# A change to a kernel

A Trainium2 kernel in raw Bass for eight cores. Each change is traced through the code before it is run; then its result is given, and at the end why.

## The inputs

The reference program's inputs, by name, type and shape, before any split over the cores:

~~~text
x: float32 [2, 1024, 256]
cond_1024: float32 [2, 256]
L0_cond_W: float32 [512, 512]
L0_cond_W_b: float32 [512]
L0_cond_U: float32 [512, 256]
L0_cond_U_b: float32 [256]
L0_attn_Wq: float32 [1024, 128]
L0_attn_Wk: float32 [256, 128]
L0_attn_Wv: float32 [256, 128]
L0_attn_Wo: float32 [256, 1024]
L0_attn_q_phase_angle: float32 [16]
L0_attn_alibi_log_slopes: float32 [16]
L0_cond2_W1: float32 [256, 256]
L0_cond2_b1: float32 [256]
L0_cond2_W2: float32 [256, 256]
L0_cond2_b2: float32 [256]
L0_ffn_Wg: float32 [8, 256]
L0_ffn_bg: float32 [8]
L0_ffn_W1: float32 [8, 64, 256]
L0_ffn_W2: float32 [8, 256, 64]
~~~

## The kernel

This version passes the check below. Parts that the changes do not touch are left out, as marked.

~~~python
from contextlib import ExitStack
import concourse.bass as bass
import numpy as np
from concourse import mybir
F32 = mybir.dt.float32
F16 = mybir.dt.float16
U32 = mybir.dt.uint32
I32 = mybir.dt.int32
ACT = mybir.ActivationFunctionType
ALU = mybir.AluOpType
AX = mybir.AxisListType
P = 128
B, T, D = 2, 1024, 256
CORES = 8
STRIPES = CORES // B
ROWS = T // STRIPES
KT = D // P
G3 = 3 * D
GT = G3 // P
WSCALE = 64.0
# ... lines 21 to 28 stand in the diff
IC = INNER // P
NB = T // P
KEY_CHUNKS = P // STEPS
QW = P // STRIPES
HALF_T = T // 2
SCORE_SCALE = HD ** -0.5
POS_SCALE = 16.0
# ... lines 36 to 42 left out
EXPERTS, RANK = 8, 64
ER = EXPERTS * RANK
MT = ER // P
QB = ROWS // P
FFN_SCALE = 2.0
# ... lines 48 to 50 left out
def build(nc, ins, out):
    with ExitStack() as ctx:
        def sb(name, shape, dt=F32):
            return ctx.enter_context(nc.sbuf_tensor(name, shape, dt))
        kept = Kept()
        kept.ident = sb("ident", [P, P])
        kept.ident16 = sb("ident16", [P, P], F16)
        kept.big_ident, kept.ident_by_key = sb("big_ident", [P, P], F16), sb("ident_by_key", [P, P], F16)
        kept.hist_hi, kept.hist_lo = (sb(name, [P, KT, NB, STEPS, KEY_CHUNKS], F16) for name in ("hist_hi", "hist_lo"))
        kept.stripe_is = sb("stripe_is", [P, STRIPES])
        kept.x_rows = sb("x_rows", [P, KT, ROWS])
        kept.wq_hi, kept.wq_lo = sb("wq_hi", [P, INNER], F16), sb("wq_lo", [P, INNER], F16)
        kept.wkv_hi, kept.wkv_lo = sb("wkv_hi", [P, 2, GROUPS * HD], F16), sb("wkv_lo", [P, 2, GROUPS * HD], F16)
        kept.woT_hi, kept.woT_lo = sb("woT_hi", [P, IC, D], F16), sb("woT_lo", [P, IC, D], F16)
        kept.w1_hi, kept.w1_lo = sb("w1_hi", [P, KT, ER], F16), sb("w1_lo", [P, KT, ER], F16)
        kept.wg_hi, kept.wg_lo = sb("wg_hi", [P, KT, EXPERTS], F16), sb("wg_lo", [P, KT, EXPERTS], F16)
        kept.w2T_hi, kept.w2T_lo = sb("w2T_hi", [P, MT, D], F16), sb("w2T_lo", [P, MT, D], F16)
        kept.bg_wide = sb("bg_wide", [P, EXPERTS])
        kept.gate = sb("gate", [P, KT])
        kept.spread = sb("spread", [64, ER], F16)
        kept.expert_no = sb("expert_no", [P, EXPERTS])
        kept.mask_q = sb("mask_q", [P, P], F16)
        kept.mask_k = sb("mask_k", [P, QW], F16)
        kept.wo_raw, kept.w1_raw, kept.w2_raw = sb("wo_raw", [P, IC, D]), sb("w1_raw", [P, KT, ER]), sb("w2_raw", [P, MT, D])
        kept.wg_raw = sb("wg_raw", [P, KT, EXPERTS])
        kept.select = sb("select", [P, STRIPES, P], F16)
        kept.q_a = sb("q_a", [P, GROUPS, NB, REP, QW], F16)
        kept.k_a = sb("k_a", [P, GROUPS, T], F16)
        kept.v_hi, kept.v_lo = sb("v_hi", [P, NB, GROUPS, 2 * HD], F16), sb("v_lo", [P, NB, GROUPS, 2 * HD], F16)
# ... lines 80 to 83 left out
def gru_phase(nc, ctx, sems, ins, kept):
    def sb(name, shape, dt=F32):
        return ctx.enter_context(nc.sbuf_tensor(name, shape, dt))
    def sem(name):
        return sems.enter_context(nc.semaphore(name))
    w_hi, w_lo = sb("w_hi", [P, 2 * KT, G3], F16), sb("w_lo", [P, 2 * KT, G3], F16)
    bias = sb("bias", [P, GT])
    scaled_bias = sb("scaled_bias", [P, GT])
# ... lines 92 to 98 stand in the diff
    t32, t_hi, t_lo = sb("t32", wide), sb("t_hi", wide, F16), sb("t_lo", wide, F16)
# ... lines 100 to 127 stand in the diff
    x_in = [sem(f"x_in{c}") for c in range(2)]
    w_in = [[sem(f"w_in{n}_{part}") for part in ("W", "U")] for n in range(2)]
    angle_in, slope_in, small_in, bias_in, h0_in, wq_in, tables_in, stripe_in, rest_in, cond_in, late_in, ident_in, keys_in = (
        sem(name) for name in ("angle_in", "slope_in", "small_in", "bias_in", "h0_in", "wq_in", "tables_in", "stripe_in", "rest_in", "cond_in", "late_in", "ident_in", "keys_in"))
    warm_set, bias_set = sem("warm_set"), sem("bias_set")
    x_hi_set, x_split = [sem(f"x_hi_set{c}") for c in range(2)], sem("x_split")
    w_hi_set, w_split = sem("w_hi_set"), sem("w_split")
    xp_sums, xp_hi_set, xp_split = sem("xp_sums"), sem("xp_hi_set"), sem("xp_split")
    angles_set, sines_set, prepared, rotated = sem("angles_set"), sem("sines_set"), sem("prepared"), sem("rotated")
    slope_exp_set, part_hi_set = sem("slope_exp_set"), sem("part_hi_set")
    layer_sums, layer_act, layer_h = sem("layer_sums"), sem("layer_act"), sem("layer_h")
    start_set = sem("start_set")
    t_hi_set, t_lo_set, uh_hi_set, uh_lo_set = sem("t_hi_set"), sem("t_lo_set"), sem("uh_hi_set"), sem("uh_lo_set")
    rh_hi_set, rh_lo_set = sem("rh_hi_set"), sem("rh_lo_set")
    r_sum, u_sum, c_sum_set = sem("r_sum"), sem("u_sum"), sem("c_sum_set")
    r_set, u_set, c_set = sem("r_set"), sem("u_set"), sem("c_set")
    rh32_set, uh32_set, t32_set, h32_set = sem("rh32_set"), sem("uh32_set"), sem("t32_set"), sem("h32_set")
# ... lines 145 to 150 stand in the diff
    HALF_STEPS, HALF_CHUNKS = STEPS // 2, CHUNKS // 2
    R, U, C = 0, 1, 2
    LAYER_AT = 3
    early = [(wkv_raw[:, n, :], kept.wkv_hi[:, n, :], kept.wkv_lo[:, n, :]) for n in range(2)]
    for n in range(2):
        half, cols = slice(HEADS // 2 * n, HEADS // 2 * (n + 1)), slice(512 * n, 512 * (n + 1))
        early += [(wq_turned[:, half, :, :].rearrange("p h d x -> p (h d x)"), kept.wq_hi[:, cols], kept.wq_lo[:, cols])]
    TURNED = 2
    late = [(kept.wg_raw[:, :, :], kept.wg_hi[:, :, :])]
    late += [(kept.w1_raw[:, k, :], kept.w1_hi[:, k, :]) for k in range(KT)]
    late += [(kept.wo_raw[:, c:c + 2, :], kept.woT_hi[:, c:c + 2, :]) for c in range(0, IC, 2)]
    late += [(kept.w2_raw[:, c:c + 2, :], kept.w2T_hi[:, c:c + 2, :]) for c in range(0, MT, 2)]
    def in_blocks(state):
        return state.rearrange("p k (b j) -> p k b j", j=KEY_CHUNKS)
    def by_head(a, n):
# ... lines 166 to 171 stand in the diff
        more = engine.value_load(unsettled[0:1, 0:1], min_val=0, max_val=P)
        with engine.If(more > 0):
            with engine.Fori(0, 2 * CHUNKS):
                again = engine.value_load(unsettled[0:1, 0:1], min_val=0, max_val=P)
                with engine.If(again > 0):
                    one_pass()
                    engine.wait_ge(verdict[name], 1)
                    engine.sem_inc(verdict[name], -1)
# ... lines 180 to 184 left out
    def _(sp):
# ... lines 186 to 221 left out
    def _(pool):
        G = nc.gpsimd
        done = 0
        def step(op):
            nonlocal done
            op.then_inc(prepared, 1)
            done += 1
            pool.wait_ge(prepared, done)
# ... lines 230 to 232 left out
        for part in TURN:
# ... lines 234 to 268 left out
        def slopes():
# ... lines 270 to 272 left out
            rest, part = slope_rest[64:67, :], slope_part[64:67, :, :]
# ... lines 274 to 281 left out
            for j in range(HEADS // 2):
                g, first = divmod(2 * j, REP)
# ... lines 284 to 291 left out
        for j, (raw, hi, lo) in enumerate(early):
            pool.wait_ge(part_hi_set, j + 1)
            step(G.tensor_tensor(lo, raw, hi, ALU.subtract))
        pool.wait_ge(layer_act, 1)
        G.tensor_tensor(c_h[:, :], c_sum[:, :], c_sig[:, :], ALU.mult).then_inc(layer_h, 1)
        pool.wait_ge(layer_act, 2)
        step(G.tensor_scalar(kept.gate[:, :], kept.gate[:, :], 1.0, None, ALU.add))
        def history():
            for q in range(STEPS):
# ... lines 301 to 307 stand in the diff
        A = nc.scalar.activation
        act.dma_start(bias[:, :], ins["gru_bias"]).then_inc(bias_in, 16)
        act.dma_start(slope[64:67, :], ins["log_slope"].broadcast_to((3, HEADS))).then_inc(slope_in, 16)
        for name, at, part_in in zip(("W", "U"), W_PARTS, w_in[0]):
            act.dma_start(w_raw[:, 0:KT, at], ins[name][0:KT * P, :].rearrange("(k p) n -> p k n", p=P)).then_inc(part_in, 16)
        act.dma_start(h0T[:, :], ins["cond"]).then_inc(h0_in, 16)
        def weights_high(n, part):
            at = W_PARTS[part]
# ... lines 316 to 355 left out
        def layer(n, to):
# ... lines 357 to 359 left out
            for m in range(KT):
                if n == 0:
                    A(c_sum[:, m:m + 1], side_bank[:, m:m + 1], ACT.Identity, bias=c_bias[:, n, m:m + 1])
                last = A(to[:, m:m + 1], side_bank[:, m:m + 1], ACT.Sigmoid, bias=c_bias[:, n, m:m + 1])
            last.then_inc(layer_act, 1)
        def keep(q):
            act.wait_ge(h32_set, q + 1)
            A(kept.hist_hi[:, :, :, q, :], in_blocks(h32[q % 2][:, :, :]), ACT.Copy).then_inc(hist_hi_set, 1)
        def from_zero(l):
            act.wait_ge(u_sum, 1)
# ... lines 370 to 376 stand in the diff
            for q in range(cold, count):
                l = first + q
                act.wait_ge(r_sum, q + 1 - cold)
                A(r_gate[:, :, :], sums(r_bank, l), ACT.Sigmoid, scale=1 / WSCALE).then_inc(r_set, 1)
                act.wait_ge(u_sum, q + 1)
                A(u_not[q % 2][:, :, :], sums(u_bank, l), ACT.Sigmoid, scale=-1 / WSCALE)
                A(u_gate[q % 3][:, :, :], sums(u_bank, l), ACT.Sigmoid, scale=1 / WSCALE).then_inc(u_set, 1)
                act.wait_ge(c_sum_set, q + 1)
# ... lines 385 to 407 stand in the diff
        V = nc.vector
        def weights_low(n, part):
            at = W_PARTS[part]
            for k in range(KT * n, KT * (n + 1)):
                dve.wait_ge(w_hi_set, 2 * KT * n + KT * part + k % KT + 1)
                V.scalar_tensor_tensor(out=w_lo[:, k, at], in0=w_raw[:, k, at], scalar=WSCALE, in1=w_hi[:, k, at],
                                       op0=ALU.mult, op1=ALU.subtract).then_inc(w_split, 1)
# ... lines 415 to 441 left out
        def warm_up():
            last = WARM - 1
# ... lines 444 to 446 left out
            for q in range(1, WARM):
                before = h32[(q - 1) % 2][:, :, :]
# ... lines 449 to 460 left out
                V.tensor_tensor(t32[:, :, :], cand, u_not[q % 2][:, :, :], ALU.mult).then_inc(t32_set, 1)
                dve.wait_ge(uh32_set, q)
                dve.wait_ge(t32_set, q)
                if q < last:
                    V.tensor_tensor(h32[q % 2][:, :, :], t32[:, :, :], uh32[:, :, :], ALU.add).then_inc(h32_set, 1)
            V.tensor_tensor(t_hi[:, :, 1:CHUNKS], t32[:, :, 0:CHUNKS - 1], uh32[:, :, 0:CHUNKS - 1], ALU.add).then_inc(t_hi_set, 1)
            V.tensor_tensor(starts[0][:, :, 1:CHUNKS], t32[:, :, 0:CHUNKS - 1], uh32[:, :, 0:CHUNKS - 1], ALU.add).then_inc(start_set, 1)
            dve.sem_inc(c_set, -WARM)
# ... lines 469 to 475 stand in the diff
                if q:
                    dve.wait_ge(h32_set, q)
                dve.wait_ge(r_set, q + 1)
                V.tensor_tensor(rh_hi[:, :, :], r_gate[:, :, :], before, ALU.mult).then_inc(rh_hi_set, 1)
                if precise:
                    V.tensor_tensor(rh32[:, :, :], r_gate[:, :, :], before, ALU.mult).then_inc(rh32_set, 1)
                    dve.wait_ge(rh32_set, q + 1)
                    V.tensor_tensor(rh_lo[:, :, :], rh32[:, :, :], rh_hi[:, :, :], ALU.subtract).then_inc(rh_lo_set, 1)
                dve.wait_ge(u_set, q + 1)
                if q < last:
                    V.tensor_tensor(uh_hi[:, :, :], u_gate[q % 3][:, :, :], before, ALU.mult).then_inc(uh_hi_set, 1)
                V.tensor_tensor(uh32[:, :, :], u_gate[q % 3][:, :, :], before, ALU.mult).then_inc(uh32_set, 1)
                if precise and q < last:
                    dve.wait_ge(uh32_set, q + 1)
                    V.tensor_tensor(uh_lo[:, :, :], uh32[:, :, :], uh_hi[:, :, :], ALU.subtract).then_inc(uh_lo_set, 1)
                dve.wait_ge(c_set, q + 1)
                not_u = u_not[q % 2][:, :, :]
                if q < last:
                    V.tensor_tensor(t_hi[:, :, :], cand, not_u, ALU.mult).then_inc(t_hi_set, 1)
                V.tensor_tensor(t32[:, :, :], cand, not_u, ALU.mult).then_inc(t32_set, 1)
                dve.wait_ge(uh32_set, q + 1)
                dve.wait_ge(t32_set, q + 1)
                if precise and q < last:
# ... lines 499 to 504 stand in the diff
                        dve.wait_ge(decay_set, q - 1)
                    V.tensor_tensor(decay[:, :, :], decay[:, :, :] if q > 1 else u_gate[0][:, :, :], u_gate[q % 3][:, :, :], ALU.mult).then_inc(decay_set, 1)
            dve.wait_ge(h32_set, STEPS)
        def take_off(precise):
            for counted_up in (r_set, u_set, c_set, h32_set, uh32_set, t32_set):
                dve.sem_inc(counted_up, -STEPS)
            if precise:
# ... lines 512 to 518 stand in the diff
            dve.wait_ge(moved, moves + 1)
# ... lines 520 to 545 stand in the diff
            dve.wait_ge(verdict["dve"], 1)
            for name in ("pe", "act", "pool"):
                dve.sem_inc(verdict[name], 1)
# ... lines 549 to 554 stand in the diff
            dve.wait_ge(compared, 1)
            V.tensor_copy(t_hi[:, :, :], starts[-1][:, :, :]).then_inc(compared, 1)
            dve.wait_ge(compared, 2)
            dve.sem_inc(compared, -2)
            V.tensor_tensor(t_lo[:, :, :], starts[-1][:, :, :], t_hi[:, :, :], ALU.subtract).then_inc(t_lo_set, 1)
# ... lines 560 to 570 stand in the diff
        MM = nc.tensor.matmul
        def keep_warm(count):
            for _ in range(count):
                MM(banks[0][0:HD, 0:GROUPS * HD], kept.v_hi[:, 0, 0, HD:2 * HD], kept.v_hi[:, 0, :, HD:2 * HD], start=True, stop=True)
        pe.wait_ge(warm_set, 1)
        pe.wait_ge(x_in[0], 16)
        keep_warm(36)
# ... lines 578 to 591 left out
        pe.wait_ge(w_split, 4 * KT)
        pe.wait_ge(ident_in, 32)
        pe.wait_ge(xp_split, len(units))
        def input_parts(quad, inputs):
            for g, bank in enumerate((r_bank, u_bank, c_bank)):
                for m in range(KT):
# ... lines 598 to 610 stand in the diff
            for n in range(count):
                MM(dst[:, n % KT, :], w_hi[:, KT, g * D:g * D + P], zeros[:, :], start=False, stop=True, skip_group_check=True)
        def take(work, count):
            for _, _mm in zip(range(count), work):
                pass
# ... lines 616 to 628 stand in the diff
                    ahead = input_parts(l // QUAD + 1, inputs) if l + QUAD < STEPS else iter(())
                if q > cold:
                    pe.wait_ge(uh_hi_set, q - cold)
                    products(r_bank, l, R, uh_hi, both)
                    products(u_bank, l, U, uh_hi, both)
                    if precise:
                        pe.wait_ge(uh_lo_set, q)
# ... lines 636 to 658 left out
                take(ahead, share - share // 2)
                take(beside, 1)
            pe.sem_inc(t_hi_set, cold - count)
            pe.sem_inc(rh_hi_set, cold - count)
            pe.sem_inc(uh_hi_set, 1 + cold - count)
            if precise:
# ... lines 665 to 670 stand in the diff
            for n, (w, rhs) in enumerate(((c1T, h0T), (c2T, c_h))):
                if n == 0:
                    pe.wait_ge(cond_in, COND)
                    pe.wait_ge(h0_in, 16)
                else:
                    yield
# ... lines 677 to 684 left out
        def check():
            pe.wait_ge(counted, 1)
            pe.sem_inc(counted, -1)
            MM(side_bank[0:1, 0:1], apart[:, :], ones[:, :], start=True, stop=True).then_inc(verdict["dve"], 1)
        def last_pass():
            one_pass(True)
            check()
# ... lines 692 to 699 stand in the diff
        until_settled(pe, "pe", last_pass)
def attention_phase(nc, ctx, sems, out, kept):
    def sb(name, shape, dt=F32):
        return ctx.enter_context(nc.sbuf_tensor(name, shape, dt))
    def sem(name):
        return sems.enter_context(nc.semaphore(f"att_{name}"))
    ident, ident16, big_ident, ident_by_key = kept.ident, kept.ident16, kept.big_ident, kept.ident_by_key
    q_a, k_a, v_hi, v_lo = kept.q_a, kept.k_a, kept.v_hi, kept.v_lo
    q_b, k_b = sb("q_b", [P, GROUPS, NB, REP, QW], F16), sb("k_b", [P, GROUPS, T], F16)
    hist_hi, hist_lo = kept.hist_hi, kept.hist_lo
# ... lines 710 to 718 left out
    share = [sb(f"share{i}", [P, 2, P]) for i in range(2)]
# ... lines 720 to 726 left out
    first, second, either, lead, weight = (sb(name, [P, QB, EXPERTS]) for name in ("first", "second", "either", "lead", "weight"))
# ... lines 728 to 733 left out
    banks = [ctx.enter_context(nc.psum_tensor(f"att_bank{i}", [P, 512], F32)) for i in range(8)]
# ... lines 735 to 754 left out
    HALF_NB = NB // 2
# ... lines 756 to 762 left out
    SIDE_BANK = [4, 5, 6, 7, 5, 6, 7, 6, 7, 6, 7, 4]
# ... lines 764 to 773 left out
    beside = [[] for _ in tiles]
    before_tiles = [("max", i) for i in range(HALF_NB)] + [("row", 0)]
    for n, count in enumerate((3, 3, 2, 0, 1, 1, 2, 1, 1, 1, 1, 1, 1, 2) + (1,) * PER_GROUP * (GROUPS - 2)):
        done = HALF_NB + sum(op == "max" for ops in beside for op, _ in ops)
# ... lines 778 to 784 left out
    def max_width(i):
        _, qb, c = maxima[i]
        return min(HALF_T, P * (qb + 1 - HALF_NB * c))
    def first_block(t):
        _, half, kb = tiles[t]
# ... lines 790 to 799 left out
    def _(sp):
# ... lines 801 to 805 left out
    def _(pool):
        G = nc.gpsimd
# ... lines 808 to 832 left out
        for _ in late:
            pass
    @block.scalar
    def _(act):
        A = nc.scalar.activation
        A(table_out[:, :], ident[:, 0:1], ACT.Exp)
        def side_high(j):
            kind, n, c = sides[j]
            bank = banks[SIDE_BANK[j]]
            act.wait_ge(side_sums, j + 1)
            if kind == "v":
                A(v_hi[:, 2 * n:2 * n + 2, :, 0:HD], bank[:, :].rearrange("p (a g d) -> p a g d", a=2, g=GROUPS), ACT.Copy,
                  scale=1 / WSCALE).then_inc(side_hi, 1)
            else:
                for e in range(2):
# ... lines 848 to 850 left out
                    else:
                        A(q_a[0:HD, n, :, e:REP:2, :], rows.rearrange("p (b a i) -> p b a i", a=2, b=NB), ACT.Copy,
                          scale=1 / WSCALE).then_inc(side_hi, 1)
# ... lines 854 to 912 left out
    def _(dve):
        V = nc.vector
# ... lines 915 to 918 left out
        def side_low(j):
            kind, n, c = sides[j]
            bank = banks[SIDE_BANK[j]]
            at = slice(HALF_T * c, HALF_T * (c + 1))
            for e in range(PARTS[kind]):
                dve.wait_ge(side_hi, parts_before[j] + e + 1)
                if kind == "v":
                    to, of, high = v_lo[:, 2 * n:2 * n + 2, :, 0:HD], bank[:, :].rearrange("p (a g d) -> p a g d", a=2, g=GROUPS), v_hi[:, 2 * n:2 * n + 2, :, 0:HD]
                elif kind == "k":
                    to, of, high = k_b[0:HD, 2 * n + e, at], bank[HD * e:HD * (e + 1), :], k_a[0:HD, 2 * n + e, at]
                else:
                    to, of, high = (q_b[HD:P, n, :, e:REP:2, :],
# ... lines 931 to 950 left out
        def take(ops):
            for op, i in ops:
                if op == "max":
                    maximum(i)
                    if i + 1 in max_before:
                        peaks(max_before.index(i + 1) - 1)
        def normalize(g, half, steps=range(4)):
# ... lines 958 to 1006 left out
        V.scalar_tensor_tensor(out=logits[:, :, :], in0=l_bank[:, 0:QB * EXPERTS].rearrange("p (q e) -> p q e", q=QB), scalar=1 / WSCALE,
                               in1=kept.bg_wide[:, :].rearrange("p (a e) -> p a e", a=1).broadcast_to((P, QB, EXPERTS)),
                               op0=ALU.mult, op1=ALU.add).then_inc(router, 1)
        dve.wait_ge(router, 1)
        for q in range(QB):
            last = V.max(top[:, q, :], logits[:, q, :])
# ... lines 1013 to 1015 left out
        for q in range(QB):
            last = V.max_index(top_no[:, q, :], top[:, q, :], logits[:, q, :])
# ... lines 1018 to 1021 left out
        for q in range(QB):
            for n, to in enumerate((first, second)):
                last = V.tensor_scalar(to[:, q, :], kept.expert_no[:, :], top_no32[:, q, n:n + 1], FFN_SCALE / 2, ALU.is_equal, ALU.mult)
# ... lines 1025 to 1030 left out
        for to, done in ((weight_split16[:, :, 0:EXPERTS], weight_hi_set), (weight, weight_hi_set)):
# ... lines 1032 to 1052 left out
        MM, turn = nc.tensor.matmul, nc.tensor.transpose
# ... lines 1054 to 1159 left out
        def take(ops):
            for op, i in ops:
                (maximum if op == "max" else row)(i)
        def keep_warm(count, bank=s_bank[1]):
# ... lines 1164 to 1233 left out
    key_rows = np.zeros((P - HD, T), np.float16)
    key_rows[0:3] = POS_SCALE * np.arange(T)
    key_rows[32] = PEAK_SCALE
# ... lines 1237 to 1265 left out
    for core in range(CORES):
# ... lines 1267 to 1271 left out
    for core in range(CORES):
# ... lines 1273 to 1275 left out
~~~

## The check

Each version is built for the chip and then run in the instruction-level simulator with its race detector on. The run must end, and the outputs must be finite and agree with the reference within bounds. A version can fail by a data race, a semaphore race, a deadlock, NaN or inf, wrong values, a read of memory that it has not written, or a refusal by the build. The simulator fills memory that was never written with NaN and refuses most reads of bytes that still belong to an earlier tile.

## Change 1, to the kernel above

~~~diff
--- before.py
+++ after.py
@@ -21,8 +21,10 @@
 STEPS = 16
 CHUNKS = T // STEPS
 QUAD = 4
-WARM = 4
+WARM = 8
 AGREE = 2.0 ** -18
+SMALL = 2.0 ** -7
+UP = 1024.0
 HEADS, GROUPS, HD = 16, 4, 64
 REP = HEADS // GROUPS
 INNER = HEADS * HD
@@ -92,7 +94,7 @@
     h0T = sb("h0T", [P, KT])
     xp_hi, xp_lo = sb("xp_hi", [P, GT, STEPS, CHUNKS], F16), sb("xp_lo", [P, GT, STEPS, CHUNKS], F16)
     wide = [P, KT, CHUNKS]
-    starts = [sb(f"start{i}", wide) for i in range(4)]
+    starts = [sb(f"start{i}", wide) for i in range(3)]
     h32 = [sb(f"h32_{i}", wide) for i in range(2)]
     rh32, rh_hi, rh_lo = sb("rh32", wide), sb("rh_hi", wide, F16), sb("rh_lo", wide, F16)
     uh32, uh_hi, uh_lo = sb("uh32", wide), sb("uh_hi", wide, F16), sb("uh_lo", wide, F16)
@@ -100,28 +102,44 @@
     r_gate = sb("r_gate", wide)
     u_gate, u_not = [sb(f"u_gate{i}", wide) for i in range(3)], [sb(f"u_not{i}", wide) for i in range(2)]
     zeros = sb("zeros", [P, CHUNKS], F16)
+    path = sb("path", [P, KT, STEPS + 1, CHUNKS], F16)
+    off = sb("off", wide, F16)
+    off_r, off_rh, off_u, off_z, off_c = (sb(name, wide, F16) for name in ("off_r", "off_rh", "off_u", "off_z", "off_c"))
+    gap, ahead_of = sb("gap", wide), sb("ahead_of", wide)
+    off_sq = sb("off_sq", wide)
     decay, miss, move = sb("decay", wide), sb("miss", wide), sb("move", wide)
-    miss_sq = sb("miss_sq", [P, KT, CHUNKS - 1])
+    miss_sq = sb("miss_sq", [P, 2, KT, CHUNKS])
     worst = sb("worst", [P, 1])
     apart = sb("apart", [P, 1])
     ones = sb("ones", [P, 1])
     unsettled = sb("unsettled", [1, 1], I32)
     table_out = sb("table_out", [P, 1])
-    angle, whole_turns = sb("angle", [P, HEADS]), sb("whole_turns", [P, HEADS])
-    sin, half_sin, cos = sb("sin", [P, HEADS]), sb("half_sin", [P, HEADS]), sb("cos", [P, HEADS])
-    slope, slope_rest = sb("slope", [P, HEADS]), sb("slope_rest", [P, HEADS])
-    slope_part = sb("slope_part", [P, 3, HEADS], F16)
-    wq_raw = sb("wq_raw", [P, HEADS, HD // 2, 2])
-    wq_turned = sb("wq_turned", [P, HEADS, HD // 2, 2])
-    even, odd = sb("even", [P, HEADS // 2, HD // 2]), sb("odd", [P, HEADS // 2, HD // 2])
-    key_rows, ident_in_time, mask_q_in_time = sb("key_rows", [P, T], F16), sb("ident_in_time", [P, P], F16), sb("mask_q_in_time", [P, P], F16)
-    wkv_raw = sb("wkv_raw", [P, 2, GROUPS * HD])
-    c_bias = sb("c_bias", [P, 2, KT])
-    c_sum, c_sig, c_h = sb("c_sum", [P, KT]), sb("c_sig", [P, KT]), sb("c_h", [P, KT])
-    xT = sb("xT", [P, KT, T])
-    xT_hi, xT_lo = sb("xT_hi", [P, KT, STEPS, CHUNKS], F16), sb("xT_lo", [P, KT, STEPS, CHUNKS], F16)
-    w_raw = sb("w_raw", [P, 2 * KT, G3])
-    c1T, c2T = sb("c1T", [P, KT, D]), sb("c2T", [P, KT, D])
+    beginning = ExitStack()
+    def early_sb(name, shape, dt=F32):
+        return beginning.enter_context(nc.sbuf_tensor(name, shape, dt))
+    angle, whole_turns = early_sb("angle", [P, HEADS]), early_sb("whole_turns", [P, HEADS])
+    sin, half_sin, cos = early_sb("sin", [P, HEADS]), early_sb("half_sin", [P, HEADS]), early_sb("cos", [P, HEADS])
+    slope, slope_rest = early_sb("slope", [P, HEADS]), early_sb("slope_rest", [P, HEADS])
+    slope_part = early_sb("slope_part", [P, 3, HEADS], F16)
+    wq_raw = early_sb("wq_raw", [P, HEADS, HD // 2, 2])
+    wq_turned = early_sb("wq_turned", [P, HEADS, HD // 2, 2])
+    even, odd = early_sb("even", [P, HEADS // 2, HD // 2]), early_sb("odd", [P, HEADS // 2, HD // 2])
+    key_rows, ident_in_time, mask_q_in_time = early_sb("key_rows", [P, T], F16), early_sb("ident_in_time", [P, P], F16), early_sb("mask_q_in_time", [P, P], F16)
+    wkv_raw = early_sb("wkv_raw", [P, 2, GROUPS * HD])
+    c_bias = early_sb("c_bias", [P, 2, KT])
+    c_sum, c_sig, c_h = early_sb("c_sum", [P, KT]), early_sb("c_sig", [P, KT]), early_sb("c_h", [P, KT])
+    xT = early_sb("xT", [P, KT, T])
+    xT_hi, xT_lo = early_sb("xT_hi", [P, KT, STEPS, CHUNKS], F16), early_sb("xT_lo", [P, KT, STEPS, CHUNKS], F16)
+    w_raw = early_sb("w_raw", [P, 2 * KT, G3])
+    c1T, c2T = early_sb("c1T", [P, KT, D]), early_sb("c2T", [P, KT, D])
+    beginning.close()
+    steps_wide, four = [P, KT, STEPS, CHUNKS], [P, KT, QUAD, CHUNKS]
+    r_at, u_at, c_at = sb("r_at", steps_wide), sb("u_at", steps_wide), sb("c_at", steps_wide)
+    u_not_at, c_sq_at, rh_hi_at = sb("u_not_at", steps_wide, F16), sb("c_sq_at", steps_wide, F16), sb("rh_hi_at", steps_wide, F16)
+    by_r, by_u, by_c = sb("by_r", steps_wide, F16), sb("by_u", steps_wide, F16), sb("by_c", steps_wide, F16)
+    rest_up = sb("rest_up", [P, KT, STEPS + 1, CHUNKS], F16)
+    rh_at, rh_lo_at = [sb(f"rh_at{i}", four) for i in range(2)], [sb(f"rh_lo_at{i}", four, F16) for i in range(2)]
+    less_c, more_c, u_less, rest = sb("less_c", four), sb("more_c", four), sb("u_less", four), [sb(f"rest{i}", four) for i in range(2)]
     banks = [ctx.enter_context(nc.psum_tensor(f"gru_bank{i}", [P, 512], F32)) for i in range(8)]
     r_bank, u_bank, c_bank, cand_bank, side_bank = banks[0:2], banks[2:4], banks[4:6], banks[6], banks[7]
     cand = cand_bank[:, 0:KT * CHUNKS].rearrange("p (k j) -> p k j", k=KT)
@@ -145,6 +163,15 @@
     decay_set = sem("decay_set")
     hist_hi_set, hist_lo_set = sem("hist_hi_set"), sem("hist_lo_set")
     moved, compared, counted = sem("moved"), sem("compared"), sem("counted")
+    path_set, ends_set = sem("path_set"), sem("ends_set")
+    r4_sum, u4_sum, c4_sum, r4_set, u4_set, c4_set, c_sq_set = (sem(name) for name in (
+        "r4_sum", "u4_sum", "c4_sum", "r4_set", "u4_set", "c4_set", "c_sq_set"))
+    rh4_set, rh4_hi_set, rh4_lo_set, less_set, more_set, u_less_set, rest_set, rest_up_set, by_set = (sem(name) for name in (
+        "rh4_set", "rh4_hi_set", "rh4_lo_set", "less_set", "more_set", "u_less_set", "rest_set", "rest_up_set", "by_set"))
+    off_start_set, off_sum, off_r_sum, off_u_sum, off_c_sum = (sem(name) for name in (
+        "off_start_set", "off_sum", "off_r_sum", "off_u_sum", "off_c_sum"))
+    off_set, off_r_set, off_rh_set, off_u_set, off_z_set, off_c_set, off_kept, off_seen = (sem(name) for name in (
+        "off_set", "off_r_set", "off_rh_set", "off_u_set", "off_z_set", "off_c_set", "off_kept", "off_seen"))
     verdict = {name: sem(f"verdict_{name}") for name in ("pe", "act", "dve", "pool")}
     W_PARTS = (slice(0, 2 * D), slice(2 * D, G3))
     units = [(c, m) for c in range(2) for m in range(GT)]
@@ -166,6 +193,14 @@
         return a.rearrange("p (h a) -> p h a", a=1).broadcast_to((a.shape[0], a.shape[1], n))
     def sums(bank, l):
         return bank[(l // QUAD) % 2][:, :].rearrange("p (m q j) -> p m q j", m=KT, q=QUAD)[:, :, l % QUAD, :]
+    off_bank = [cand_bank, side_bank]
+    def off_at(n):
+        return off_bank[n % 2][:, :].rearrange("p (s k j) -> p s k j", s=4, k=KT)[:, n // 2 % 4, :, :]
+    def quad(a, n):
+        return a[:, :, QUAD * n:QUAD * (n + 1), :]
+    def four_sums(bank, n):
+        return bank[n % 2][:, :].rearrange("p (k q j) -> p k q j", k=KT, q=QUAD)
+    QUADS = STEPS // QUAD
     def until_settled(engine, name, one_pass):
         engine.wait_ge(verdict[name], 1)
         engine.sem_inc(verdict[name], -1)
@@ -301,7 +336,24 @@
                 pool.wait_ge(hist_hi_set, q + 1)
                 G.tensor_tensor(kept.hist_lo[:, :, :, q, :], in_blocks(h32[q % 2][:, :, :]), kept.hist_hi[:, :, :, q, :], ALU.subtract).then_inc(hist_lo_set, 1)
             pool.sem_inc(hist_hi_set, -STEPS)
-        history()
+        def history_from_path():
+            pool.wait_ge(path_set, 1 + STEPS)
+            pool.wait_ge(off_r_set, 1)
+            step(G.memset(miss_sq[:, :, :, :], 0.0))
+            for q in range(STEPS):
+                last = G.tensor_copy(kept.hist_hi[:, :, :, q, :], in_blocks(path[:, :, q + 1, :]))
+            step(last)
+        def sizes():
+            pool.wait_ge(off_start_set, 2)
+            step(G.tensor_scalar(off_sq[:, :, :], rest_up[:, :, 0, :], 1 / UP, None, ALU.mult))
+            step(G.tensor_tensor(miss_sq[:, 1, :, :], off_sq[:, :, :], off_sq[:, :, :], ALU.mult))
+            for q in range(STEPS - 1):
+                pool.wait_ge(off_kept, q + 1)
+                step(G.tensor_tensor(in_blocks(off_sq[:, :, :]), kept.hist_lo[:, :, :, q, :], kept.hist_lo[:, :, :, q, :], ALU.mult))
+                step(G.tensor_tensor(miss_sq[:, 1, :, :], miss_sq[:, 1, :, :], off_sq[:, :, :], ALU.add))
+            pool.sem_inc(off_seen, 1)
+        history_from_path()
+        sizes()
         until_settled(pool, "pool", history)
     @block.scalar
     def _(act):
@@ -370,7 +422,37 @@
             A(u_not[0][:, :, :], sums(u_bank, l), ACT.Sigmoid, scale=-1 / WSCALE)
             act.wait_ge(c_sum_set, 1)
             A(cand, sums(c_bank, l), ACT.Tanh, scale=1 / WSCALE).then_inc(c_set, 1)
-        def one_pass(first=0, beside=None, layers=None, kept_too=False):
+        def keep_path(q):
+            act.wait_ge(h32_set, q + 1)
+            A(path[:, :, q + 1, :], h32[q % 2][:, :, :], ACT.Copy).then_inc(path_set, 1)
+        def evaluate():
+            for n in range(QUADS + 2):
+                if n < QUADS:
+                    act.wait_ge(r4_sum, n + 1)
+                    A(quad(r_at, n), four_sums(r_bank, n), ACT.Sigmoid, scale=1 / WSCALE).then_inc(r4_set, 1)
+                    act.wait_ge(u4_sum, n + 1)
+                    A(quad(u_not_at, n), four_sums(u_bank, n), ACT.Sigmoid, scale=-1 / WSCALE)
+                    A(quad(u_at, n), four_sums(u_bank, n), ACT.Sigmoid, scale=1 / WSCALE).then_inc(u4_set, 1)
+                    act.wait_ge(rh4_set, n + 1)
+                    A(quad(rh_hi_at, n), rh_at[n % 2][:, :, :, :], ACT.Copy).then_inc(rh4_hi_set, 1)
+                if 1 <= n <= QUADS:
+                    act.wait_ge(c4_sum, n)
+                    A(quad(c_at, n - 1), four_sums(c_bank, n - 1), ACT.Tanh, scale=1 / WSCALE).then_inc(c4_set, 1)
+                    act.wait_ge(c4_set, n)
+                    A(quad(c_sq_at, n - 1), quad(c_at, n - 1), ACT.Square).then_inc(c_sq_set, 1)
+                if n >= 2:
+                    act.wait_ge(rest_set, n - 1)
+                    first = QUAD * (n - 2) + 1
+                    A(rest_up[:, :, first:first + QUAD, :], rest[n % 2][:, :, :, :], ACT.Copy, scale=UP).then_inc(rest_up_set, 1)
+        def linear_pass(number):
+            before = (STEPS + 1) * number
+            for l in range(STEPS + 1):
+                act.wait_ge(off_sum, before + l + 1)
+                if l < STEPS:
+                    A(off[:, :, :], off_at(l), ACT.Copy).then_inc(off_set, 1)
+                if number and l:
+                    A(kept.hist_lo[:, :, :, l - 1, :], in_blocks(off_at(l)), ACT.Copy, scale=1 / UP).then_inc(off_kept, 1)
+        def one_pass(first=0, beside=None, layers=None, kept_too=False, path_too=False):
             count, cold = STEPS - first, int(first > 0)
             if cold:
                 from_zero(first)
@@ -385,23 +467,28 @@
                 A(cand, sums(c_bank, l), ACT.Tanh, scale=1 / WSCALE).then_inc(c_set, 1)
                 if kept_too and q:
                     keep(q - 1)
+                if path_too and q:
+                    keep_path(q - 1)
                 if beside is not None:
                     next(beside, None)
                 if layers and q in layers:
                     layer(*layers[q])
             if kept_too:
                 keep(count - 1)
+            if path_too:
+                keep_path(count - 1)
             act.sem_inc(r_sum, cold - count)
             for counted_up in (u_sum, c_sum_set):
                 act.sem_inc(counted_up, -count)
         work = preparation()
         one_pass(STEPS - WARM, work)
         one_pass(0, work)
-        one_pass(0, work, {LAYER_AT + 5: (0, c_sig), LAYER_AT + 10: (1, kept.gate)})
-        one_pass(0, work)
+        one_pass(0, work, {LAYER_AT + 5: (0, c_sig), LAYER_AT + 10: (1, kept.gate)}, path_too=True)
+        evaluate()
         for _ in work:
             pass
-        one_pass(kept_too=True)
+        for number in range(2):
+            linear_pass(number)
         until_settled(act, "act", lambda: one_pass(kept_too=True))
     @block.vector
     def _(dve):
@@ -469,7 +556,83 @@
             for counted_up in (r_set, u_set, uh32_set, t32_set, h32_set):
                 dve.sem_inc(counted_up, 1 - WARM)
             dve.wait_ge(start_set, 2)
-        def steps(start, precise, with_decay=True, kept_too=False):
+        def evaluate():
+            for n in range(QUADS + 1):
+                if n < QUADS:
+                    dve.wait_ge(r4_set, n + 1)
+                    V.tensor_tensor(rh_at[n % 2][:, :, :, :], quad(r_at, n), quad(path, n), ALU.mult).then_inc(rh4_set, 1)
+                if n:
+                    m, after = n - 1, path[:, :, QUAD * (n - 1) + 1:QUAD * n + 1, :]
+                    dve.wait_ge(c4_set, n)
+                    if m:
+                        dve.wait_ge(by_set, 3 * m)
+                    V.tensor_tensor(less_c[:, :, :, :], quad(path, m), quad(c_at, m), ALU.subtract).then_inc(less_set, 1)
+                    V.tensor_tensor(more_c[:, :, :, :], quad(c_at, m), after, ALU.subtract).then_inc(more_set, 1)
+                if n < QUADS:
+                    dve.wait_ge(rh4_hi_set, n + 1)
+                    V.tensor_tensor(rh_lo_at[n % 2][:, :, :, :], rh_at[n % 2][:, :, :, :], quad(rh_hi_at, n), ALU.subtract).then_inc(rh4_lo_set, 1)
+                if n:
+                    dve.wait_ge(less_set, n)
+                    V.tensor_tensor(u_less[:, :, :, :], quad(u_at, m), less_c[:, :, :, :], ALU.mult).then_inc(u_less_set, 1)
+                    dve.wait_ge(c_sq_set, n)
+                    V.scalar_tensor_tensor(out=quad(by_c, m), in0=quad(c_sq_at, m), scalar=1.0, in1=quad(u_not_at, m), op0=ALU.subtract, op1=ALU.mult).then_inc(by_set, 1)
+                    dve.wait_ge(more_set, n)
+                    dve.wait_ge(u_less_set, n)
+                    if m >= 2:
+                        dve.wait_ge(rest_up_set, m - 1)
+                    V.tensor_tensor(rest[m % 2][:, :, :, :], u_less[:, :, :, :], more_c[:, :, :, :], ALU.add).then_inc(rest_set, 1)
+                    V.scalar_tensor_tensor(out=quad(by_u, m), in0=quad(u_at, m), scalar=1.0, in1=u_less[:, :, :, :], op0=ALU.subtract, op1=ALU.mult).then_inc(by_set, 1)
+                if n < QUADS:
+                    dve.wait_ge(rh4_set, n + 1)
+                    V.scalar_tensor_tensor(out=quad(by_r, n), in0=quad(r_at, n), scalar=1.0, in1=rh_at[n % 2][:, :, :, :], op0=ALU.subtract, op1=ALU.mult).then_inc(by_set, 1)
+        def linear_pass(number):
+            done = STEPS * number
+            for l in range(STEPS):
+                d = off_at(l)
+                dve.wait_ge(off_sum, (STEPS + 1) * number + l + 1)
+                V.scalar_tensor_tensor(out=off_r[:, :, :], in0=d, scalar=-1.0, in1=r_at[:, :, l, :], op0=ALU.mult, op1=ALU.mult).then_inc(off_r_set, 1)
+                dve.wait_ge(off_r_sum, done + l + 1)
+                V.scalar_tensor_tensor(out=off_rh[:, :, :], in0=sums(r_bank, l), scalar=1 / WSCALE, in1=by_r[:, :, l, :], op0=ALU.mult, op1=ALU.mult).then_inc(off_rh_set, 1)
+                V.tensor_tensor(off_u[:, :, :], d, u_at[:, :, l, :], ALU.mult).then_inc(off_u_set, 1)
+                dve.wait_ge(off_u_sum, done + l + 1)
+                V.scalar_tensor_tensor(out=off_z[:, :, :], in0=sums(u_bank, l), scalar=-1 / WSCALE, in1=by_u[:, :, l, :], op0=ALU.mult, op1=ALU.mult).then_inc(off_z_set, 1)
+                dve.wait_ge(off_c_sum, done + l + 1)
+                V.scalar_tensor_tensor(out=off_c[:, :, :], in0=sums(c_bank, l), scalar=1 / WSCALE, in1=by_c[:, :, l, :], op0=ALU.mult, op1=ALU.mult).then_inc(off_c_set, 1)
+            dve.wait_ge(off_sum, (STEPS + 1) * (number + 1))
+        def off_start(now):
+            V.tensor_tensor(t32[:, :, :], now[:, :, :], path[:, :, 0, :], ALU.subtract).then_inc(moved, 1)
+            dve.wait_ge(path_set, 1 + STEPS)
+            V.tensor_tensor(gap[:, :, 0:CHUNKS - 1], path[:, :, STEPS, 0:CHUNKS - 1], path[:, :, 0, 1:CHUNKS], ALU.subtract).then_inc(moved, 1)
+            dve.wait_ge(moved, moves + 1)
+            V.tensor_scalar(rest_up[:, :, 0, :], t32[:, :, :], UP, None, ALU.mult).then_inc(off_start_set, 1)
+        def aim(number):
+            dve.wait_ge(off_start_set, number + 1)
+            V.scalar_tensor_tensor(out=ahead_of[:, :, 0:CHUNKS - 1], in0=gap[:, :, 0:CHUNKS - 1], scalar=-UP, in1=rest_up[:, :, 0, 1:CHUNKS],
+                                   op0=ALU.mult, op1=ALU.add).then_inc(moved, 1)
+        def correct_off():
+            nonlocal moves
+            V.tensor_tensor(miss[:, :, 0:CHUNKS - 1], off_at(STEPS)[:, :, 0:CHUNKS - 1], ahead_of[:, :, 0:CHUNKS - 1], ALU.subtract).then_inc(moved, 1)
+            dve.wait_ge(moved, moves + 1)
+            for k in range(KT):
+                V.tensor_tensor_scan(move[:, k, 1:CHUNKS], decay[:, k, 0:CHUNKS - 1], miss[:, k, 0:CHUNKS - 1], 0.0, ALU.mult, ALU.add).then_inc(moved, 1)
+            moves += 1 + KT
+            dve.wait_ge(moved, moves)
+            V.tensor_tensor(rest_up[:, :, 0, :], rest_up[:, :, 0, :], move[:, :, :], ALU.add).then_inc(off_start_set, 1)
+        def compare_off():
+            ratio = (SMALL / (AGREE * UP)) ** 2
+            V.tensor_tensor(miss[:, :, 0:CHUNKS - 1], off_at(STEPS)[:, :, 0:CHUNKS - 1], ahead_of[:, :, 0:CHUNKS - 1], ALU.subtract).then_inc(compared, 1)
+            dve.wait_ge(compared, 1)
+            dve.wait_ge(off_seen, 1)
+            V.scalar_tensor_tensor(out=miss_sq[:, 0, :, 0:CHUNKS - 1], in0=miss[:, :, 0:CHUNKS - 1], scalar=ratio, in1=miss[:, :, 0:CHUNKS - 1],
+                                   op0=ALU.mult, op1=ALU.mult).then_inc(compared, 1)
+            dve.wait_ge(compared, 2)
+            V.tensor_reduce(worst[:, :], miss_sq[:, :, :, :].rearrange("p a k j -> p (a k j)"), AX.X, ALU.max).then_inc(compared, 1)
+            dve.wait_ge(compared, 3)
+            V.tensor_scalar(apart[:, :], worst[:, :], SMALL ** 2, None, ALU.is_gt).then_inc(counted, 1)
+            dve.sem_inc(compared, -3)
+            V.scalar_tensor_tensor(out=ends[:, :, :], in0=off_at(STEPS), scalar=1 / UP, in1=path[:, :, STEPS, :], op0=ALU.mult, op1=ALU.add).then_inc(ends_set, 1)
+            dve.wait_ge(ends_set, 1)
+        def steps(start, precise, with_decay=True, kept_too=False, path_too=False):
             last = STEPS - 1
             for q in range(STEPS):
                 before = h32[(q - 1) % 2][:, :, :] if q else start[:, :, :]
@@ -499,6 +662,8 @@
                     V.tensor_tensor(t_lo[:, :, :], t32[:, :, :], t_hi[:, :, :], ALU.subtract).then_inc(t_lo_set, 1)
                 if kept_too and q >= 2:
                     dve.wait_ge(hist_lo_set, q - 1)
+                if path_too and q >= 2:
+                    dve.wait_ge(path_set, q)
                 V.tensor_tensor(h32[q % 2][:, :, :], t32[:, :, :], uh32[:, :, :], ALU.add).then_inc(h32_set, 1)
                 if with_decay and q:
                     if q > 1:
@@ -512,7 +677,7 @@
                 dve.sem_inc(rh32_set, -STEPS)
         ends = h32[(STEPS - 1) % 2]
         moves = 0
-        def correct(was, now, precise):
+        def correct(was, now, last):
             nonlocal moves
             V.tensor_tensor(miss[:, :, 0:CHUNKS - 1], ends[:, :, 0:CHUNKS - 1], was[:, :, 1:CHUNKS], ALU.subtract).then_inc(moved, 1)
             dve.wait_ge(decay_set, STEPS - 1)
@@ -520,26 +685,24 @@
             for k in range(KT):
                 V.tensor_tensor_scan(move[:, k, 1:CHUNKS], decay[:, k, 0:CHUNKS - 1], miss[:, k, 0:CHUNKS - 1], 0.0, ALU.mult, ALU.add).then_inc(moved, 1)
             dve.wait_ge(moved, moves + 1 + KT)
-            V.tensor_tensor(t_hi[:, :, :], was[:, :, :], move[:, :, :], ALU.add).then_inc(t_hi_set, 1)
+            if not last:
+                V.tensor_tensor(t_hi[:, :, :], was[:, :, :], move[:, :, :], ALU.add).then_inc(t_hi_set, 1)
             V.tensor_tensor(now[:, :, :], was[:, :, :], move[:, :, :], ALU.add).then_inc(moved, 1)
             moves += 2 + KT
             dve.wait_ge(moved, moves)
-            if precise:
-                V.tensor_tensor(t_lo[:, :, :], now[:, :, :], t_hi[:, :, :], ALU.subtract).then_inc(t_lo_set, 1)
+            if not last:
+                V.tensor_tensor(path[:, :, 0, :], was[:, :, :], move[:, :, :], ALU.add).then_inc(path_set, 1)
             dve.sem_inc(decay_set, 1 - STEPS)
         def compare():
             V.tensor_tensor(miss[:, :, 0:CHUNKS - 1], ends[:, :, 0:CHUNKS - 1], starts[-1][:, :, 1:CHUNKS], ALU.subtract).then_inc(compared, 1)
             dve.wait_ge(compared, 1)
-            V.tensor_tensor(miss_sq[:, :, :], miss[:, :, 0:CHUNKS - 1], miss[:, :, 0:CHUNKS - 1], ALU.mult).then_inc(compared, 1)
+            V.tensor_tensor(miss_sq[:, 0, :, 0:CHUNKS - 1], miss[:, :, 0:CHUNKS - 1], miss[:, :, 0:CHUNKS - 1], ALU.mult).then_inc(compared, 1)
             dve.wait_ge(compared, 2)
-            V.tensor_reduce(worst[:, :], miss_sq[:, :, :].rearrange("p k j -> p (k j)"), AX.X, ALU.max).then_inc(compared, 1)
+            V.tensor_reduce(worst[:, :], miss_sq[:, 0, :, :].rearrange("p k j -> p (k j)"), AX.X, ALU.max).then_inc(compared, 1)
             dve.wait_ge(compared, 3)
             V.tensor_scalar(apart[:, :], worst[:, :], AGREE ** 2, None, ALU.is_gt).then_inc(counted, 1)
             dve.sem_inc(compared, -3)
         def conclude():
-            dve.wait_ge(hist_lo_set, STEPS)
-            dve.sem_inc(hist_lo_set, -STEPS)
-            take_off(True)
             dve.wait_ge(verdict["dve"], 1)
             dve.sem_inc(verdict["dve"], -1)
             V.tensor_copy(unsettled[:, :], side_bank[0:1, 0:1]).then_inc(verdict["dve"], 1)
@@ -549,6 +712,9 @@
         def last_pass():
             steps(starts[-1], True, with_decay=False, kept_too=True)
             compare()
+            dve.wait_ge(hist_lo_set, STEPS)
+            dve.sem_inc(hist_lo_set, -STEPS)
+            take_off(True)
             conclude()
         def again():
             V.tensor_copy(starts[-1][:, :, 1:CHUNKS], ends[:, :, 0:CHUNKS - 1]).then_inc(compared, 1)
@@ -560,11 +726,27 @@
             dve.sem_inc(t_hi_set, 1)
             last_pass()
         warm_up()
-        for i, (precise, next_precise) in enumerate(((False, False), (False, True), (True, True))):
-            steps(starts[i], precise)
-            take_off(precise)
-            correct(starts[i], starts[i + 1], next_precise)
-        last_pass()
+        for i in range(2):
+            steps(starts[i], False, path_too=(i == 1))
+            if i == 0:
+                take_off(False)
+            correct(starts[i], starts[i + 1], i == 1)
+        off_start(starts[-1])
+        take_off(False)
+        evaluate()
+        moves += 2
+        aim(0)
+        moves += 1
+        dve.wait_ge(by_set, 3 * QUADS)
+        linear_pass(0)
+        dve.wait_ge(moved, moves)
+        correct_off()
+        aim(1)
+        moves += 1
+        linear_pass(1)
+        dve.wait_ge(moved, moves)
+        compare_off()
+        conclude()
         until_settled(dve, "dve", again)
     @block.tensor
     def _(pe):
@@ -598,13 +780,13 @@
                     for i, xp in enumerate(inputs):
                         yield MM(bank[quad % 2][:, 256 * m:256 * (m + 1)], kept.ident16[:, :], xp[:, KT * g + m, QUAD * quad:QUAD * (quad + 1), :],
                                  start=(m == 0 and i == 0), stop=True, skip_group_check=True)
-        def products(bank, l, g, of, weights):
+        def products(bank, l, g, of, weights, fresh=False):
             dst = sums(bank, l)
             for k in range(KT):
                 for w in weights:
                     for m in range(KT):
                         mm = MM(dst[:, m, :], w[:, KT + k, g * D + m * P:g * D + (m + 1) * P], of[:, k, :],
-                                start=False, stop=True, skip_group_check=True)
+                                start=(fresh and m == k == 0), stop=True, skip_group_check=True)
             return mm
         def add_zeros(bank, l, g, count):
             dst = sums(bank, l)
@@ -616,13 +798,13 @@
         def one_pass(precise, inputs=(xp_hi, xp_lo), first=0, beside=iter(())):
             both = (w_hi, w_lo) if precise else (w_hi,)
             count, cold = STEPS - first, int(first > 0)
-            share = -(-KT * GT // 2 * len(inputs) // QUAD)
+            share = -(-KT * GT // 2 * len(inputs) // (QUAD - (first + cold) % QUAD))
             for n, mm in enumerate(input_parts(first // QUAD, inputs)):
                 if cold and n == 2 * KT * len(inputs) - 1:
                     mm.then_inc(u_sum, 1)
             if cold:
                 mm.then_inc(c_sum_set, 1)
-            ahead = iter(())
+            ahead = input_parts(first // QUAD + 1, inputs) if cold else iter(())
             for q in range(cold, count):
                 l = first + q
                 if l % QUAD == 0:
@@ -665,6 +847,84 @@
                 for counted_up in (t_lo_set, rh_lo_set):
                     pe.sem_inc(counted_up, -count)
                 pe.sem_inc(uh_lo_set, 1 - count)
+        def four_inputs(bank, n, g):
+            for m in range(KT):
+                for i, xp in enumerate((xp_hi, xp_lo)):
+                    MM(four_sums(bank, n)[:, m, :, :], kept.ident16[:, :], xp[:, KT * g + m, QUAD * n:QUAD * (n + 1), :],
+                       start=(m == 0 and i == 0), stop=True, skip_group_check=True)
+        def four_products(bank, n, g, of, weights):
+            for w in weights:
+                for k in range(KT):
+                    for m in range(KT):
+                        mm = MM(four_sums(bank, n)[:, m, :, :], w[:, KT + k, g * D + m * P:g * D + (m + 1) * P], of[:, k, :, :],
+                                start=False, stop=True, skip_group_check=True)
+            return mm
+        def evaluate():
+            pe.wait_ge(path_set, 1 + STEPS)
+            for n in range(QUADS + 1):
+                if n < QUADS:
+                    if n >= 2:
+                        pe.wait_ge(r4_set, n - 1)
+                        pe.wait_ge(u4_set, n - 1)
+                    four_inputs(r_bank, n, R)
+                    four_products(r_bank, n, R, quad(path, n), (w_hi, w_lo)).then_inc(r4_sum, 1)
+                    four_inputs(u_bank, n, U)
+                    four_products(u_bank, n, U, quad(path, n), (w_hi, w_lo)).then_inc(u4_sum, 1)
+                if n:
+                    if n >= 3:
+                        pe.wait_ge(c4_set, n - 2)
+                    four_inputs(c_bank, n - 1, C)
+                    pe.wait_ge(rh4_hi_set, n)
+                    four_products(c_bank, n - 1, C, quad(rh_hi_at, n - 1), (w_hi, w_lo))
+                    pe.wait_ge(rh4_lo_set, n)
+                    four_products(c_bank, n - 1, C, rh_lo_at[(n - 1) % 2][:, :, :, :], (w_hi,)).then_inc(c4_sum, 1)
+        def rest_products(n):
+            skip = int(n == 0)
+            for k in range(KT):
+                for m in range(KT):
+                    yield MM(four_sums(r_bank, n)[:, m, skip:, :], w_hi[:, KT + k, R * D + m * P:R * D + (m + 1) * P],
+                             rest_up[:, k, QUAD * n + skip:QUAD * (n + 1), :], start=(m == k == 0), stop=True, skip_group_check=True)
+        def add_off(n, part):
+            return MM(off_at(n), kept.ident16[:, :], part, start=False, stop=True, skip_group_check=True)
+        def linear_pass(number):
+            done = STEPS * number
+            pe.wait_ge(rest_up_set, 1)
+            for _ in rest_products(0):
+                pass
+            pe.wait_ge(off_start_set, number + 1)
+            start = rest_up[:, :, 0, :]
+            MM(off_at(0), kept.ident16[:, :], start, start=True, stop=True, skip_group_check=True).then_inc(off_sum, 1)
+            products(r_bank, 0, R, start, (w_hi,)).then_inc(off_r_sum, 1)
+            for l in range(STEPS):
+                fresh = l % QUAD == 0
+                if fresh and l + QUAD < STEPS:
+                    pe.wait_ge(rest_up_set, l // QUAD + 2)
+                    ahead = rest_products(l // QUAD + 1)
+                if l:
+                    pe.wait_ge(off_c_set, done + l)
+                    add_off(l, off_c[:, :, :]).then_inc(off_sum, 1)
+                    products(r_bank, l, R, off_c, (w_hi,)).then_inc(off_r_sum, 1)
+                take(ahead, 1)
+                pe.wait_ge(off_r_set, done + l + 1)
+                products(c_bank, l, C, off_r, (w_hi,), fresh)
+                pe.wait_ge(off_set, done + l + 1)
+                products(u_bank, l, U, off, (w_hi,), fresh).then_inc(off_u_sum, 1)
+                pe.wait_ge(off_rh_set, done + l + 1)
+                products(c_bank, l, C, off_rh, (w_hi,)).then_inc(off_c_sum, 1)
+                n = l + 1
+                if number and l:
+                    pe.wait_ge(off_kept, l)
+                MM(off_at(n), kept.ident16[:, :], rest_up[:, :, n, :], start=(n // 2 % 4 == 0), stop=True, skip_group_check=True)
+                pe.wait_ge(off_u_set, done + l + 1)
+                add_off(n, off_u[:, :, :])
+                if n < STEPS:
+                    products(r_bank, n, R, off_u, (w_hi,))
+                pe.wait_ge(off_z_set, done + l + 1)
+                add_off(n, off_z[:, :, :])
+                if n < STEPS:
+                    products(r_bank, n, R, off_z, (w_hi,))
+            pe.wait_ge(off_c_set, done + STEPS)
+            add_off(STEPS, off_c[:, :, :]).then_inc(off_sum, 1)
         def layers():
             for _ in range(LAYER_AT):
                 yield
@@ -692,8 +952,9 @@
         one_pass(False, (xp_hi,), STEPS - WARM)
         one_pass(False, (xp_hi,))
         one_pass(False, beside=layers())
-        one_pass(True)
-        one_pass(True)
+        evaluate()
+        linear_pass(0)
+        linear_pass(1)
         keep_warm(8)
         check()
         keep_warm(8)
~~~

### Trace

1. Hunks in order.
- Constants: `WARM` 4→8, `SMALL`, `UP`.
- SBUF: three `starts`; new `path`, `off*`, `gap`, `ahead_of`, `off_sq`; larger `miss_sq`; early tensors closed by `beginning.close()`, then `r_at` … `rest` allocated there.
- 31 semaphores; `off_at` over `cand_bank`/`side_bank`; `quad`, `four_sums`.
- Pool: `history_from_path`, `sizes`.
- ACT: `keep_path`, `evaluate`, `linear_pass`, new schedule.
- DVE: the same phases, `off_start`, `aim`, `correct_off`, `compare_off`; `take_off(True)` moved to `last_pass`.
- PE: `fresh`, new `share` and `ahead`, `evaluate`, `rest_products`, `linear_pass`.

2. Space. Does GRU still fit? `kept` sums to 85784 bytes per partition (v 16384, raw weights 16448, q_a and k_a 16384, woT 8192, hist 8192, the rest). `w_hi/lo` 12288 and `xp` 24576 plus small ones reach 122704; the wide state through `zeros` reaches 131536; `path` 4352, six `off` 1536, three fp32 1536, `decay/miss/move` 1536, `miss_sq` 1024, scalars 20: about 141540. Overlay: 24576 + 24576 + 4352 + 4096 + 2048 + 6144 + 4096 = 69888, against about 48200 of early tensors. Total about 211430. The Trainium skill's SBUF page gives about 208 KiB usable, 212992. About 1.5 KB remains, on the printed allocations.

3. Overlay. Who still uses the early bytes when `evaluate` writes? `r_at` covers the angles and `wq_raw`; `u_at` covers `wkv_raw`, `c_h`, `key_rows`; `c_at` covers `xT`; the fp16 tables cover `w_raw`, `c1T`, `c2T`. Pool finishes the `early` loop with `step` waits before `layer_h`, which PE needs for layer 1, which ACT reads in `layer` before `evaluate`. ACT's leftover `work` runs after `evaluate`; the printed `late` list reads only `kept.*_raw`. By step 13 of pass three it has been advanced more often than before (7+16+13 against 3+16+13). Some users of `key_rows` and `xT` are in left-out lines.

4. WARM=8. `first=8`, `cold=1`, l = 9..15. `share` = ceil(6/(4−1)) = 2. `ahead = input_parts(3)` yields 6 matmuls, taken at l=9, 10, 11, complete before l=12. The counters taken off use `WARM` or `count`: 6, 7 and 8. Closed.

5. `path_set`. Can its two sources be confused? `correct(…, i == 1)` is not last at i=0, so DVE adds 1 then, with `path[:, :, 0, :]`. ACT adds 16 in pass three. At q=2 DVE waits 2: `keep_path(0)` is done and h32[0] may be overwritten. At q=15 it waits 15, meaning `keep_path(13)`. The final value is 17, matching `1 + STEPS`. ACT's `h32_set` waits need the count intact: for i=1, `take_off(False)` follows `off_start`, which waits for 17. For i=0 it precedes `correct`, whose `t_hi` starts the next pass. `t_hi_set` balances at 1+15−16.

6. `evaluate`, cycle check.
- n=0: PE r4, u4; ACT; DVE `rh4`; ACT `rh4_hi`; DVE `rh4_lo`, by_set=1.
- n=1: PE does quad 1, then c(0) from `rh4_lo_set` 1; ACT needs `rh4_set` 2, issued at DVE's n=1 start, then gives c4 and square. DVE ends at by_set 4.
- n=3: DVE m=2 waits `rest_up_set` 1, given by ACT at n=2.
- n=4: waits `rest_up_set` 2, given at ACT n=3. ACT n=5 takes `rest_set` 4.
by_set ends at 12 = `3 * QUADS`. PE reuses r/u banks after `r4_set` and `u4_set` n−1, and c after `c4_set` n−2. `rh_lo_at[0]` is rewritten at n=2 after `c4_set` 2, past PE's read. No cycle.

7. Same-engine reads on DVE: `less_set`, `more_set`, `u_less_set` are each waited before use, and `rh4_set` before `by_r`. `u_at` has no direct wait, but `c4_set` follows `u4_set` on ACT, whose queue the PSUM page calls strict FIFO.

8. Linear pass counts. Per pass `off_sum` is 1+15+1 = 17, the stride used by ACT and DVE. The four DVE stage counters and `off_set` advance 16, matching `done`. At l=0 PE needs `rest_up_set` 1 (columns 1..4), next rest product 2 (4..7), at l=8 four (12..15). `rest_products` yields 4, one per l. Closed.

9. PSUM flags. `off_at(n)` starts at n = 0, 1, 8, 9, 16, exactly each bank's slot 0; other slots find cleared bits and overwrite. When n=8 clears `cand_bank`, n=6 has been read: `off_u_set` and `off_set` for 6 were waited. `rest_products(0)` skips column 0 after starting the bank, so `products(r_bank, 0, …)` overwrites there with k=0 and adds k=1. `fresh` clears each c and u bank once per quad.

10. PSUM banks. Does PE write a bank being read? ACT and DVE read `off_at(l)` while PE writes `off_at(l+1)` in the other bank. For l+2, pass two waits `off_kept` l+1. While DVE reads `r_bank`, `ahead` goes to the other r bank, and the next r products follow `off_rh_set`. u and c readers are waited before the next l. ACT's `off` copy and DVE's `off_r` may read one bank together. The PSUM page says that on silicon even two reads collide; an address race between reads does not exist, and whether the simulator flags it is unknown. This stays a risk.

11. Unwritten data. `miss_sq` column 63 of half 0 is zeroed by Pool's memset; DVE writes after `off_seen`. `rest_up` column 0 comes from `off_start`, columns 1..16 from ACT. `path` has 17 written columns. `hist_lo` q is written at l=q+1; Pool waits `off_kept` q+1. All closed.

12. Values. `rest` = u(h−c)+c−h_after, the residual. `off_r` and `off_rh` are both negative and `by_c` = (c²−1)(1−u), so the product is positive; `by_u` is negative and takes −1/WSCALE. The signs are right. History is path plus off/UP. The path is built from `w_hi`, but `evaluate` uses both weight halves. A large correction exceeds `SMALL` and goes to the exact fallback, whose counters start at zero (`t_hi_set` 0, then 1 in `again`).

13. `moved`. `off_start` adds 2, `aim` 1, `correct_off` 1+KT, and `moves` follows each. `compared` returns to 0. `ends` is written before `conclude`, and `ends_set` is waited.

14. Weighing. No certain fault appears. The riskiest new access is the overlay written by `evaluate`; the chain Pool `layer_h` → PE layer 1 → ACT `layer` closes what is printed. Left-out users of early tensors and the simultaneous reads of step 10 remain, then fp16 accuracy. The forecast is a pass.

Verdict before the run: it passes the check (chance of passing: 73 in 100).

### Result

The version failed with a data race.

~~~text
PsumBankConflict: PSUM bank conflict (core 0): DVE READ(gru_bank6) and the earlier Activation READ(gru_bank6) both use PSUM bank 6, partitions 0-31, and nothing orders them: the earlier instruction is Activation instruction #266 and engine DVE is only synchronized with Activation instructions through #263.
Prior Instruction I-870 : ACT Activation wait:S[off_sum]>=1 out=[dt.float16@off_set:[[128, 128], [1, 128]]] in=[dt.float32@gru_bank6_set:[[512, 128], [1, 128]], 0, 1, 0] func=ActivationFunctionType.Copy  update:S[off_set]++1
Current Instruction I-1854 : DVE TensorScalarPtr wait:S[off_sum]>=1 out=[dt.float16@off_r_set:[[128, 128], [1, 128]]] in=[dt.float32@gru_bank6_set:[[512, 128], [1, 128]], -1, dt.float32@r_at_set:[[2048, 128], [1024, 2], [1, 64]]] op0=AluOpType.mult reverse0=False op1=AluOpType.mult reverse1=False apply_transpose=False is_tensor_scalar_addr=False is_scalar_tensor_tensor=True is_tensor_tensor_scan=False negate_second_output=False  update:S[off_r_set]++1
~~~

## Trying a fix

Step 10 found this fault: bank 6 is `cand_bank`, I-870 is the `off` copy and I-1854 is `off_r`, both released by `off_sum` 1. DVE must wait for `off_set`, and in pass two for `off_kept`, because the `hist_lo` copies read the same bank through `off_at(STEPS)`.

~~~diff
--- before.py
+++ after.py
@@ -591,4 +591,7 @@
                 d = off_at(l)
                 dve.wait_ge(off_sum, (STEPS + 1) * number + l + 1)
+                dve.wait_ge(off_set, done + l + 1)
+                if number and l:
+                    dve.wait_ge(off_kept, l)
                 V.scalar_tensor_tensor(out=off_r[:, :, :], in0=d, scalar=-1.0, in1=r_at[:, :, l, :], op0=ALU.mult, op1=ALU.mult).then_inc(off_r_set, 1)
                 dve.wait_ge(off_r_sum, done + l + 1)
@@ -600,4 +603,6 @@
                 V.scalar_tensor_tensor(out=off_c[:, :, :], in0=sums(c_bank, l), scalar=1 / WSCALE, in1=by_c[:, :, l, :], op0=ALU.mult, op1=ALU.mult).then_inc(off_c_set, 1)
             dve.wait_ge(off_sum, (STEPS + 1) * (number + 1))
+            if number:
+                dve.wait_ge(off_kept, STEPS)
         def off_start(now):
             V.tensor_tensor(t32[:, :, :], now[:, :, :], path[:, :, 0, :], ALU.subtract).then_inc(moved, 1)
~~~

ACT raises `off_set` to `done + l + 1` and `off_kept` to l after only `off_sum`, so the waits order its reads before DVE's and close no cycle. The last `off_kept` is 16, matching `STEPS`. ACT's next read of a bank follows DVE's earlier reads through PE's waits on `off_r_set` and `off_u_set`. No count or space changes. What remains is the unseen part of the run: the accuracy of the two linear passes and the fallback. Chance of passing: 77 in 100.

The patched version passed the check.

The run confirms that the added waits close the conflict and that nothing else fails in this check; it does not show whether the fallback was entered, and the patched version was not run on a chip. One DVE read is ordered by another wait than the two that the try named for ACT's next read of a bank: the `miss` read of `off_at(STEPS)` at the end of pass one comes before ACT's read of `off_at(0)` in pass two through PE's wait for `off_start_set` 2. It cures the fault. It gives up the overlap of `off_r` with ACT's `off` copy, and in pass two with the `hist_lo` copy too. For `l` above 0 in pass two the `off_set` wait adds nothing, since `off_kept` follows it. No run tested the `off_kept` waits alone.

## Why change 1 failed

The deciding rule, from the Trainium skill's PSUM page: two engines in one bank and quadrant must be ordered, reads included. That page measured ScalarE-read with VectorE-read raising `PSUM_COLLISION` on 20 of 20 executes, colliding readers mostly getting wrong data. A chip would likely be harmed where the reads overlap; this kernel was not run on one. Before the change, in the printed passes, ACT wrote `cand` and DVE read it only after `c_set`, so the two were ordered.

The trace in hindsight. Step 10 reached the exact pair, then let it go: "an address race between reads does not exist, and whether the simulator flags it is unknown". The PSUM page, as that step itself noted, says reads against reads collide, so the pair was a fault to rank first. "May read one bank together" was too soft: both waits take the same `off_sum` value and no other wait stands between. Step 14 then wrote "No certain fault appears".

Step 10 also missed a second place. In pass two ACT's copy of `off_at(STEPS)` and the `miss` read in `compare_off` both wait only for `off_sum` 34. `off_seen` covers `off_kept` through 15, not 16, so even the later `ends` read was unordered. DVE's `off_u` read of `d` was not ordered with ACT's `off` copy either, and in pass two neither `off_r` nor `off_u` was ordered with the `hist_lo` copies. No run reported these pairs; the patched version orders them all.

The recounts in steps 4, 5 and 6 hold. The totals in step 8 hold too, but DVE has five stage counters there, not four: `off_r_set`, `off_rh_set`, `off_u_set`, `off_z_set` and `off_c_set`.

To carry over. When a change lets two different engines use one PSUM bank in the same 32-partition quadrant, look for a chain of waits that orders the two accesses; both being reads does not close the case, and waiting for the same semaphore count does not order them.
